# A change to a kernel

A Trainium2 kernel in raw Bass. Each change is traced through the code before it is run; then its result is given, and at the end why.

## The inputs

From the reference program:

~~~python
kernel_name = 'mk_macaron_d1_jaxref_r8_722041'
_drawn_inputs = setup_inputs
def setup_inputs(seed: int=0):
    np.random.seed(seed)
    _w = jnp.asarray
    def _L0_attn_setup():
        import jax, jax.numpy as jnp
        import numpy as np
        import math
        B, T, C = (4, 256, 128)
        H, DQK, DV = (16, 64, 64)
        key = jax.random.key(seed)
        k1, k2, k3, k4, k5 = jax.random.split(key, 5)
        x_q = jax.random.normal(k1, (B, T, C), dtype=jnp.float32)
        w_q = jax.random.normal(k2, (H, DQK, C), dtype=jnp.float32) / math.sqrt(C)
        w_k = jax.random.normal(k3, (H, DQK, C), dtype=jnp.float32) / math.sqrt(C)
        w_v = jax.random.normal(k4, (H, DV, C), dtype=jnp.float32) / math.sqrt(C)
        w_o = jax.random.normal(k5, (DV * H, C), dtype=jnp.float32) / math.sqrt(C)
        return {'x_q': x_q, 'w_q': w_q, 'w_k': w_k, 'w_v': w_v, 'w_o': w_o}
    _L0_attn_in = _L0_attn_setup()
    def _L0_ffn_setup():
        import jax, jax.numpy as jnp
        import numpy as np
        DIM = 128
        def _reference_tuple_inner(x, W_r, W_k, W_v, mu_r, mu_k):
            B, T, C = x.shape
            x_prev = jnp.concatenate([jnp.zeros((B, 1, C), x.dtype), x[:, :-1, :]], axis=1)
            xr = mu_r * x + (1.0 - mu_r) * x_prev
            xk = mu_k * x + (1.0 - mu_k) * x_prev
            r = jax.nn.sigmoid(jnp.einsum('btc,dc->btd', xr, W_r))
            k = jnp.einsum('btc,dc->btd', xk, W_k)
            k_act = jnp.square(jax.nn.relu(k))
            out = r * jnp.einsum('btc,dc->btd', k_act, W_v)
            new_state = x[:, -1, :]
            return (out, new_state)
        key = jax.random.key(seed)
        ks = jax.random.split(key, 6)
        B, T, C = (8, 256, DIM)
        x = jax.random.normal(ks[0], (B, T, C), dtype=jnp.float32)
        s = 1.0 / np.sqrt(C)
        W_r = jax.random.uniform(ks[1], (C, C), jnp.float32, -s, s)
        W_k = jax.random.uniform(ks[2], (C, C), jnp.float32, -s, s)
        W_v = jax.random.uniform(ks[3], (C, C), jnp.float32, -s, s)
        mu_r = jax.random.uniform(ks[4], (C,), jnp.float32)
        mu_k = jax.random.uniform(ks[5], (C,), jnp.float32)
        return {'x': x, 'W_r': W_r, 'W_k': W_k, 'W_v': W_v, 'mu_r': mu_r, 'mu_k': mu_k}
    _L0_ffn_in = _L0_ffn_setup()
    _d = {'L0_attn_x_q': _L0_attn_in['x_q'], 'L0_attn_w_q': _L0_attn_in['w_q'], 'L0_attn_w_k': _L0_attn_in['w_k'], 'L0_attn_w_v': _L0_attn_in['w_v'], 'L0_attn_w_o': _L0_attn_in['w_o'], 'L0_ffn_W_r': _L0_ffn_in['W_r'], 'L0_ffn_W_k': _L0_ffn_in['W_k'], 'L0_ffn_W_v': _L0_ffn_in['W_v'], 'L0_ffn_mu_r': _L0_ffn_in['mu_r'], 'L0_ffn_mu_k': _L0_ffn_in['mu_k']}
    _x0 = _d['L0_attn_x_q']
    _d['L0_attn_x_q'] = jax.random.normal(jax.random.fold_in(jax.random.key(seed), 1), (1, 2048, 128), dtype=_x0.dtype)
    del _x0
    return _d
def setup_inputs(seed=0):
    import zlib
    import numpy as np
    out = dict(_drawn_inputs(seed))
    spreads = {}
    factors = {'L0_ffn_W_r': 3.316, 'L0_ffn_mu_r': 6.571}
    for name, (base, spread) in spreads.items():
        noise = np.random.default_rng([zlib.crc32(name.encode()), seed]).standard_normal(out[name].shape)
        drawn = base * np.exp(spread * noise) if base else spread * noise
        out[name] = jnp.asarray(drawn.astype(out[name].dtype))
    for name, factor in factors.items():
        out[name] = (out[name] * factor).astype(out[name].dtype)
    return out
~~~

## The kernel

This version passes the check below. Parts that the changes do not touch are left out, as marked.

~~~python
import numpy as np
import concourse.bass as bass
from concourse import mybir
from contextlib import ExitStack
C = 128
T = 2048
H = 16
D = 64
PAIRS = H // 2
CH = 512
NC = T // CH
TB = 128
BPC = CH // TB
NT = T // TB
EPS = 1e-5
SCALE = D ** -0.5
POOL_FROM = 320
UNITS = [(c, j, max(0, j - BPC * c) * TB) for c in range(NC) for j in range(BPC * (c + 1))]
NU = len(UNITS)
LAST = [UNITS.index((c, BPC * (c + 1) - 1, CH - TB)) for c in range(NC)]
PIECES = [(c, b, a, k) for c in range(NC) for b in range(BPC) for a in range(2) for k in range(c + 1)]
NM = len(PIECES)
LEAD = 42
NP = 4
ST_RING = 3
KH, KL, QH, QL = range(4)
PROJ, MROW, SUMS, OUTP, RECIP, NORM = "proj", "mrow", "sums", "outp", "recip", "norm"
SIDE = {1: (SUMS, -1, 3, 0), 4: (MROW, 0, 2, 0), 6: (PROJ, 1, 0, 0), 7: (PROJ, 1, 0, 1),
        8: (PROJ, 1, 0, 2), 9: (OUTP, -1, 3, 0), 10: (SUMS, 0, 0, 0), 11: (PROJ, 1, 1, 0),
        13: (PROJ, 1, 1, 1), 14: (PROJ, 1, 1, 2), 16: (OUTP, 0, 0, 0), 17: (SUMS, 0, 1, 0),
        18: (PROJ, 1, 2, 0), 19: (PROJ, 1, 2, 1), 20: (MROW, 0, 3, 0), 21: (PROJ, 1, 2, 2),
        23: (OUTP, 0, 1, 0), 24: (MROW, 1, 0, 0), 25: (SUMS, 0, 2, 0), 32: (OUTP, 0, 2, 0),
        33: (MROW, 1, 1, 0), 34: (PROJ, 1, 3, 0), 35: (PROJ, 1, 3, 1), 37: (PROJ, 1, 3, 2)}
DVE_SIDE = {3: (RECIP, -1, 3, 0), 7: (NORM, -1, 3, 0), 12: (RECIP, 0, 0, 0), 14: (NORM, 0, 0, 0),
            19: (RECIP, 0, 1, 0), 21: (NORM, 0, 1, 0), 27: (RECIP, 0, 2, 0), 30: (NORM, 0, 2, 0)}
MAXIMA = {3: (2, 0), 19: (3, 0), 23: (0, 1), 31: (1, 1)}
LEAD_0 = 24
SIDE_0 = {u: s for u, s in SIDE.items() if s[1] >= 0 and s[:3] != (MROW, 0, 2)}
SIDE_0.update({0: (PROJ, 0, 3, 0), 1: (PROJ, 0, 3, 1), 2: (PROJ, 0, 3, 2), 9: (MROW, 0, 2, 0)})
MAXIMA_0 = {8: (2, 0), 19: (3, 0), 23: (0, 1), 31: (1, 1)}
def slots_of(p, steps, first=None):
    if p.i is None and p.n == 0:
        return first or {u: s for u, s in steps.items() if s[1] >= 0}
    if p.i is None:
        return {u: s for u, s in steps.items() if s[1] < 1}
    return steps
def pieces_in(p, u):
    def before(u):
        return min(LEAD_0 + 3 * u, LEAD + 2 * u) if p.i is None and p.n == 0 else LEAD + 2 * u
    return [(p, g) if g < NM else (p.ahead(1), g - NM) for g in range(before(u), before(u + 1))
            if g < NM or p.i is not None or p.n == 0]
PE_START = [("mean", 0), ("mean", 1), ("mean", 2), ("mean", 3), ("var", 0), ("var", 1), ("spread", 0),
            ("var", 2), ("spread", 1), ("var", 3), ("spread", 2), ("spread", 3), ("mixed", 0),
            ("mixed", 1), ("value", 0), ("mixed", 2), ("value", 1), ("mean", 4), ("mixed", 3),
            ("value", 2), ("mean", 5), ("var", 4), ("value", 3), ("spread", 4), ("var", 5),
            ("mean", 6), ("spread", 5), ("proj", 0, 0), ("var", 6), ("mean", 7), ("proj", 0, 1),
            ("spread", 6), ("var", 7), ("spread", 7), ("proj", 0, 2), ("proj", 1, 0), ("proj", 1, 1),
            ("proj", 1, 2), ("proj", 2, 0), ("max", 0, 4), ("proj", 2, 1), ("max", 4, 8),
            ("proj", 2, 2), ("max", 8, 12), ("mrow", 0), ("max", 12, 24), ("mrow", 1)]
ACT_START = [("square", 0), ("square", 1), ("square", 2), ("square", 3), ("deviation", 0),
             ("deviation", 1), ("deviation", 2), ("previous", 0), ("deviation", 3), ("previous", 1),
             ("weights",), ("nonlinear", 0), ("previous", 2), ("nonlinear", 1), ("previous", 3),
             ("nonlinear", 2), ("square", 4), ("nonlinear", 3), ("deviation", 4), ("square", 5),
             ("high", 0), ("deviation", 5), ("square", 6), ("proj", 0, 0), ("deviation", 6),
             ("high", 1), ("square", 7), ("proj", 0, 1), ("deviation", 7), ("high", 2),
             ("high", 3), ("proj", 0, 2), ("proj", 1, 0), ("proj", 1, 1), ("proj", 1, 2),
             ("proj", 2, 0), ("proj", 2, 1), ("proj", 2, 2), ("mrow", 0), ("mrow", 1)]
DVE_START = [("center", 0), ("center", 1), ("center", 2), ("center", 3), ("inverse", 0),
             ("inverse", 1), ("scale", 0), ("inverse", 2), ("scale", 1), ("mix", 0), ("inverse", 3),
             ("scale", 2), ("mix", 1), ("scale", 3), ("weights",), ("mix", 2), ("update", 0),
             ("mix", 3), ("update", 1), ("center", 4), ("update", 2), ("center", 5), ("inverse", 4),
             ("update", 3), ("scale", 4), ("inverse", 5), ("center", 6), ("low", 0), ("scale", 5),
             ("inverse", 6), ("proj", 0, 0), ("center", 7), ("low", 1), ("proj", 0, 1), ("scale", 6),
             ("inverse", 7), ("scale", 7), ("low", 2), ("low", 3), ("proj", 1, 0),
             ("proj", 1, 1), ("proj", 2, 0), ("max", 0, 4), ("proj", 2, 1), ("max", 4, 8),
             ("neg", 0), ("max", 8, 24), ("neg", 1)]
HALF = CH // 2
PE_LAST = [("mean", 0), ("mean", 1), ("var", 0), ("var", 1), ("spread", 0), ("spread", 1),
           ("mixed", 0), ("mixed", 1), ("value", 0), ("value", 1)]
ACT_LAST = [("square", 0), ("square", 1), ("deviation", 0), ("deviation", 1), ("previous", 0),
            ("previous", 1), ("nonlinear", 0), ("nonlinear", 1)]
DVE_LAST = [("center", 0), ("center", 1), ("inverse", 0), ("inverse", 1), ("scale", 0), ("scale", 1),
            ("mix", 0), ("mix", 1), ("update", 0), ("update", 1)]
END_FIRST = {0: 19, 1: 25, 2: 33}
PE_END = {0: ("mean",), 1: ("var",), 2: ("spread",), 4: ("mixed",), 5: ("value",)}
ACT_END = {1: ("deviation",), 4: ("gate",)}
DVE_END = {0: ("center", "square"), 1: ("inverse",), 2: ("scale", "previous", "mix"),
           4: ("relu2",), 5: ("update",)}
def end_steps(steps, u):
    return [(name, c) for c, u0 in END_FIRST.items() for name in steps.get(u - u0, ())]
class Pair:
    def __init__(self, n, i=None, eng=None, bases=None):
        self.n, self.i, self.eng, self.bases = n, i, eng, bases
    def ahead(self, k):
        return Pair(self.n + k, self.i, self.eng, self.bases)
    def parity(self):
        return self.n % 2
    def count(self, sem, per_pair, index, each=1):
        fixed = (per_pair * self.n + index + 1) * each
        if self.i is None:
            return fixed
        if sem.name not in self.bases:
            self.bases[sem.name] = self.eng.snap(self.i * (2 * per_pair * each))
        return self.bases[sem.name] + fixed
def wait(eng, sem, pair, per_pair, index, each=1):
    n = pair.count(sem, per_pair, index, each)
    if not (isinstance(n, int) and n <= 0):
        eng.wait_ge(sem, n)
def over_pairs(nc, eng, body):
    body(Pair(0))
    with eng.Fori(0, (PAIRS - 2) // 2) as i:
        bases = {}
        body(Pair(1, i, eng, bases))
        body(Pair(2, i, eng, bases))
    body(Pair(PAIRS - 1))
def macaron_kernel(nc, x_t, w_qkv, w_o, w_r, w_k, w_v, mu_r, mu_k, out_t):
    f32, f32r, bf16 = mybir.dt.float32, mybir.dt.float32r, mybir.dt.bfloat16
    ALU, ACT, AX = mybir.AluOpType, mybir.ActivationFunctionType, mybir.AxisListType
    ctx = ExitStack()
    with ctx:
        def sb(name, shape, dt=f32):
            return ctx.enter_context(nc.sbuf_tensor(name, shape, dt))
        def sem(name):
            return ctx.enter_context(nc.semaphore(name))
# ... lines 125 to 165 left out
        def piece_of(flat, n):
            return flat[:, n * CH:(n + 1) * CH]
        def span(i):
            if i < 3 * NC - 1:
                return chunk(i % NC), slice(0, CH)
            h = i - (3 * NC - 1)
            return (slice((NC - 1) * CH + h * HALF, (NC - 1) * CH + (h + 1) * HALF),
                    slice(h * HALF, (h + 1) * HALF))
        def norm_of(i):
            return i if i < NC else i + NC
        def xc(i):
            return piece_of(pflat, i % NC) if i < 2 * NC else piece_of(hflat, 0)
        def sq(i):
            return piece_of(pflat, 4 + i % 2) if i < 2 * NC else piece_of(hflat, 1)
        def mixed(i, n):
            if i >= NC:
                return piece_of(hflat, 2 + n)
            return piece_of(pflat, 6 + n) if i % 2 == 0 else (lrow, yraw)[n][:, :]
        def gate_of(i):
            return piece_of(aflat, i % 2) if i < NC else piece_of(lflat, 0)
        def act_of(i):
            return piece_of(aflat, 2 + i % 2) if i < NC else piece_of(lflat, 1)
        def relu_of(i):
            return rb[:, :] if i < NC else piece_of(lflat, 3)
        def gated(i):
            return yn[:, :] if i < NC else piece_of(lflat, 2)
        ps = ctx.enter_context(nc.psum_tensor("ps", [128, 8, CH], f32))
        misc = ps[:, 7, :]
        def bank_of(kind, p, c, k):
            early = kind == PROJ and p.i is None and p.n == 0 and c < NC - 1
            return ps[:, 4, :] if early and (3 * c + k) % 2 else misc
        def max_bank(p, g):
            early = p.i is None and p.n == 0 and g < LEAD_0
            return ((5, 6, 0, 1)[g % 4], 4) if early else (5 + g % 2, 2)
        def norm_bank(i):
            return i % NC if i < 2 * NC else 5 if i < 3 * NC else 0
        def mix_bank(i, n):
            return 4 + n if i < NC else 6 - n if i < 2 * NC else 1 - n
        def value_bank(i):
            return 6 if i < 2 * NC else 1
# ... lines 206 to 225 left out
        def chunk(c):
            return slice(c * CH, (c + 1) * CH)
        def slot_of(u):
            return u % NP
        def st_bank(tile):
            return tile % ST_RING
        @block.sync
        def _(sp):
# ... lines 234 to 242 left out
            def operands(p, c):
                s, par = c % 2, p.parity()
                wait(sp, s_hv, p, 12, 3 * c + 1)
                wait(sp, s_lo, p, 8, 2 * c + 1)
                wait(sp, s_st, p.ahead(-2), 2 * NU, 2 * NU - 1)
                wait(sp, s_st, p.ahead(-1), 2 * NU, 2 * LAST[c] + 1)
                key, query = par * NC + c, 2 * NC + c
                both = slice(key, query + 1, query - key)
                for a in range(2):
                    rows = slice(D * a, D * a + D)
                    for to, k_from, q_from in ((terms1[0:D], KH, QH), (terms1[D:128], KL, QH),
                                               (terms2[0:D], KH, QL)):
                        sp.dma_start(to[:, both, a, :].bitcast(f32),
                                     split[rows, s, k_from:q_from + 1:q_from - k_from, :].bitcast(f32))\
                            .then_inc(d_a[c], 16)
            def row_max(p, c):
                wait(sp, s_mr, p, NC, c)
                sp.dma_start(terms2[64:65, 2 * NC + c, :, :].rearrange("o a t -> o (a t)")
                             .rearrange("o (r t) -> o r t", t=TB).bitcast(f32),
                             mrow[:, :].bitcast(f32)).then_inc(d_m, 16)
            def spread(p, c):
                wait(sp, s_lr, p, NC, c)
                wait(sp, s_rc, p, NC, c - 1)
                for a in range(2):
                    sp.dma_start(rcol[D * a:D * a + D, :], lrow[D * a:D * a + 1, :]
                                 .rearrange("o (r t) -> o r t", t=8)).then_inc(d_l, 16)
                wait(sp, s_rc, p, NC, c)
                wait(sp, d_b, p, NC, c - 1, 32)
                sp.dma_start(irow[:, :].rearrange("o (r t) -> o r t", t=8), icol[:, :]).then_inc(d_i, 16)
                wait(sp, d_i, p, NC, c, 16)
                wait(sp, s_yn, p, NC, c - 1)
                for a in range(2):
                    sp.dma_start(rb[D * a:D * a + D, :], irow[0:1, a * CH:(a + 1) * CH]
                                 .unsqueeze(1).to_broadcast([1, D, CH])).then_inc(d_b, 16)
            zero = Pair(0)
            operands(zero, 0)
            operands(zero, 1)
            wait(sp, s_wl, zero, 1, 0)
            sp.dma_start(w_raw[:, :], w_qkv[1]).then_inc(d_w, 16)
            row_max(zero, 0)
            operands(zero, 2)
            row_max(zero, 1)
            operands(zero, 3)
            def body(p):
                more = p.i is not None or p.n < PAIRS - 1
                nxt = p.ahead(1)
                if more:
                    first = 1 + p.n if p.i is None else p.i * 2 + (1 + p.n)
                if more and p.n:
                    wait(sp, s_wl, p, 1, 0)
                    sp.dma_start(w_raw[:, :], w_qkv[bass.ds(first, 1), :, :].rearrange("o c n -> (o c) n"))\
                        .then_inc(d_w, 16)
                if p.n:
                    spread(p.ahead(-1), 3)
                if p.n:
                    row_max(p, 2)
                if more:
                    operands(nxt, 0)
                if not p.n:
                    row_max(p, 2)
                if more:
                    wait(sp, s_op, p.ahead(-1), NC, NC - 1)
                    sp.dma_start(wo[:, nxt.parity(), :],
                                 w_o.rearrange("(n r) c -> n r c", r=128)[bass.ds(first, 1), :, :]
                                 .rearrange("o r c -> (o r) c")).then_inc(d_wo, 16)
                spread(p, 0)
                if more:
                    operands(nxt, 1)
                spread(p, 1)
                row_max(p, 3)
                if more:
                    operands(nxt, 2)
                    row_max(nxt, 0)
                spread(p, 2)
                if more:
                    row_max(nxt, 1)
                    operands(nxt, 3)
            over_pairs(nc, sp, body)
            for i in range(2 * NC, 3 * NC + 1):
                xs, _ = span(i)
                sp.wait_ge(f_x, i - NC + 1)
                sp.dma_start(out_t[:, xs], x[:, xs]).then_inc(d_out, 16)
            sp.wait_ge(d_out, 16 * (NC + 1))
        @block.tensor
        def _(pe):
            def normal(step, i):
                xs, own = span(i)
                blocks = (own.stop - own.start) // TB
                if step == "mean":
                    if i < NC:
                        pe.wait_ge(d_in[i], 16)
                    elif i < 2 * NC:
                        pe.wait_ge(f_x, i - NC + 1)
                    else:
                        pe.wait_ge(s_xa, NC * (PAIRS - 1) + i - 2 * NC + 1)
                        if i == 2 * NC:
                            pe.wait_ge(s_rd, NM * PAIRS)
                        else:
                            pe.wait_ge(f_x, min(i - NC, 2 * NC - 1))
                    pe.matmul(ps[:, norm_bank(i), own], mean_w[:, :], x[:, xs],
                              start=True, stop=True).then_inc(l_mean, 1)
                elif step == "var":
                    pe.wait_ge(l_sq, i + 1)
                    for b in range(own.start // TB, own.start // TB + blocks):
                        col = own.start + b - own.start // TB
                        mm = pe.matmul(ps[:, norm_bank(i), col:col + 1], sq(i)[:, b * TB:(b + 1) * TB],
                                       mean_w[:, 0:1], start=True, stop=True)
                    mm.then_inc(l_var, 1)
                else:
                    pe.wait_ge(l_rs, i + 1)
                    for b in range(blocks):
                        t = BPC * i + b
                        to = own.start + b * TB
                        mm = pe.matmul(ps[:, norm_bank(i), to:to + TB],
                                       rinv[:, t:t + 1].to_broadcast([128, 128]), ident[:, :],
                                       start=True, stop=True)
                    mm.then_inc(l_sp, 1)
            def feed_forward(step, i):
                _, own = span(norm_of(i))
                if step == "mixed":
                    for n in range(2):
                        pe.wait_ge(f_mix, 2 * i + n + 1)
                        if 0 < i < NC:
                            pe.wait_ge((f_r, f_k)[n], i)
                        pe.matmul(ps[:, mix_bank(i, n), own], wf[:, n, :], mixed(i, n)[:, own],
                                  start=True, stop=True).then_inc(f_z, 1)
                else:
                    pe.wait_ge(f_ka, i + 1)
                    if i >= NC:
                        pe.wait_ge(f_r, i + 1)
                    elif i:
                        pe.wait_ge(f_g, i)
                    pe.matmul(ps[:, value_bank(i), own], wf[:, 2, :], act_of(i)[:, own], start=True, stop=True)\
                        .then_inc(f_v, 1)
            tasks = []
            def bank_free(bank):
                before = [t for t in tasks if bank_of(*t).offset == bank.offset]
                if before:
                    tasks.remove(before[0])
                    kind, p, c, k = before[0]
                    if kind == PROJ:
                        if k < 2:
                            wait(pe, s_lo, p, 8, 2 * c + k)
                        else:
                            wait(pe, s_hv, p, 12, 3 * c + 2)
                    else:
                        wait(pe, {MROW: s_mr, SUMS: s_lr, OUTP: s_xa}[kind], p, NC, c)
            def task(kind, p, c, k):
                bank = bank_of(kind, p, c, k)
                bank_free(bank)
                tasks.append((kind, p, c, k))
                if kind == PROJ:
                    if p.i is None and p.n == 0 and k == 0:
                        pe.wait_ge(l_hi, c + 1)
                        pe.wait_ge(l_lo, c + 1)
                    if c == 0 and k == 0:
                        wait(pe, s_wl, p, 1, 0)
                    if k < 2:
                        for n, (w, xx) in enumerate(((wh, xh), (wl, xh), (wh, xl))):
                            mm = pe.matmul(bank[:, :], w[:, k * 128:(k + 1) * 128], xx[:, chunk(c)],
                                           start=n == 0, stop=n == 2)
                    else:
                        for b in range(BPC):
                            t = BPC * c + b
                            for n, (w, xx) in enumerate(((wh, xh), (wl, xh), (wh, xl))):
                                mm = pe.matmul(bank[:, b * TB:(b + 1) * TB], xx[:, t * TB:(t + 1) * TB],
                                               w[:, 256:384], start=n == 0, stop=n == 2)
                    mm.then_inc(s_pj, 1)
                elif kind == MROW:
                    wait(pe, s_nm, p, NC, c)
                    pe.transpose(misc[0:8, 0:128], neg[:, c % 2, :], ident[:, :]).then_inc(s_mt, 1)
                elif kind == SUMS:
                    wait(pe, s_ac, p, NU, LAST[c])
                    wait(pe, s_pa, p, NU, LAST[c])
                    for a in range(2):
                        mm = pe.matmul(misc[D * a:D * a + D, :], ones[:, :], part[:, c % 2, a, :],
                                       start=True, stop=True)
                    mm.then_inc(s_sum, 1)
                else:
                    wait(pe, s_yn, p, NC, c)
                    wait(pe, d_wo, p, 1, 0, 16)
                    pe.matmul(misc[:, :], wo[:, p.parity(), :], yn[:, :], start=True, stop=True)\
                        .then_inc(s_op, 1)
# ... lines 426 to 439 left out
            def scores(p, u, a):
                c, j, off = UNITS[u]
                n = 2 * u + a
                if j == 0 and a == 0:
                    wait(pe, d_m, p, NC, c, 16)
                wait(pe, s_ex, p, 2 * NU, n - ST_RING if n >= ST_RING else n - 2)
                bank = ps[:, st_bank(n), :]
                blk = slice(j % BPC * TB, (j % BPC + 1) * TB)
                pe.matmul(bank[:, off:CH], terms1[:, p.parity() * NC + j // BPC, a, blk],
                          terms1[:, 2 * NC + c, a, off:CH], start=True, stop=False)
                pe.matmul(bank[:, off:CH], terms2[:, p.parity() * NC + j // BPC, a, blk],
                          terms2[:, 2 * NC + c, a, off:CH], start=False, stop=True).then_inc(s_st, 1)
# ... lines 452 to 467 left out
            for what, *rest in PE_START:
                if what in ("mean", "var", "spread"):
                    normal(what, rest[0])
                elif what in ("mixed", "value"):
                    if rest[0] == 0 and what == "mixed":
                        pe.wait_ge(d_c, 48)
                    feed_forward(what, rest[0])
# ... lines 475 to 479 left out
                elif what == "proj":
                    task(PROJ, zero, *rest)
                else:
                    task(MROW, zero, rest[0], 0)
            pe.wait_ge(s_set, 6)
            def end_step(step, c):
                if step in ("mixed", "value"):
                    feed_forward(step, NC + c)
                else:
                    normal(step, 2 * NC + c)
            def body(p):
                more = p.i is not None or p.n < PAIRS - 1
                side = slots_of(p, SIDE, SIDE_0)
                for u in range(NU):
                    pieces = pieces_in(p, u)
# ... lines 495 to 506 left out
                    if u in side:
                        kind, k, c, n = side[u]
                        task(kind, p.ahead(k), c, n)
                    if not more:
                        for step, c in end_steps(PE_END, u):
                            end_step(step, c)
                if more:
                    tasks.clear()
                    kind, k, c, n = SIDE[max(SIDE)]
                    tasks.append((kind, p.ahead(k), c, n))
            over_pairs(nc, pe, body)
            last = Pair(PAIRS - 1)
            weighted(last, NU - 2)
            weighted(last, NU - 1)
            task(SUMS, last, NC - 1, 0)
            for h in range(2):
                pe.wait_ge(s_yn, NC * PAIRS + h)
# ... lines 524 to 529 left out
        def _(act):
# ... lines 531 to 562 left out
                else:
                    step("gate", i)
                    act.wait_ge(f_z, 2 * i + 2)
                    relu = relu_of(i)[:, own]
                    if i >= 2:
                        act.wait_ge(f_v, i - 1 if i < NC else 2 * NC - 1)
                    if i:
                        act.wait_ge(f_ka, i if i < NC else 2 * NC - 1)
                    act.activation(relu, ps[:, mix_bank(i, 1), own], ACT.Relu).then_inc(f_k, 1)
                    act.wait_ge(f_k, i + 1)
                    act.activation(act_of(i)[:, own], relu, ACT.Square).then_inc(f_ka, 1)
            def split_weights(p):
                wait(act, d_w, p, 1, 0, 16)
                wait(act, s_pj, p.ahead(-1), 12, 11)
                act.activation(wh[:, :], w_raw[:, :], ACT.Copy).then_inc(s_wh, 1)
            def task(kind, p, c, k):
                bank = bank_of(kind, p, c, k)
                if kind == PROJ:
                    wait(act, s_pj, p, 12, 3 * c + k)
                    if k < 2:
                        if k == 0:
                            if c >= 2:
                                wait(act, d_a[c - 2], p, 1, 0, 96)
                            else:
                                wait(act, d_a[c + 2], p.ahead(-1), 1, 0, 96)
                        act.activation(split[:, c % 2, (QH, KH)[k], :], bank[:, :], ACT.Copy).then_inc(s_hv, 1)
                    else:
                        wait(act, s_pv, p.ahead(-2), NU, NU - 1)
                        v0 = p.parity() * NT + BPC * c
                        act.activation(vals[:, v0:v0 + BPC, :].rearrange("p b c -> p (b c)"), bank[:, :],
                                       ACT.Copy).then_inc(s_hv, 1)
                elif kind == MROW:
                    wait(act, s_mt, p, NC, c)
                    wait(act, d_m, p, NC, c - 1, 16)
                    act.activation(mrow[:, :], misc[0:8, 0:128], ACT.Copy).then_inc(s_mr, 1)
                elif kind == SUMS:
                    wait(act, s_sum, p, NC, c)
                    wait(act, d_l, p, NC, c - 1, 32)
                    act.activation(lrow[:, :], misc[:, :], ACT.Copy).then_inc(s_lr, 1)
                    wait(act, s_pv, p, NU, LAST[c])
                    wait(act, s_yn, p, NC, c - 1)
                    act.activation(yraw[:, :], ps[:, 3 + c % 2, :], ACT.Copy).then_inc(s_yr, 1)
            zero = Pair(0)
            act.wait_ge(s_set, 5)
            act.activation(warm[:, 0:1], eps[:, :], ACT.Sqrt)
            for what, *rest in ACT_START:
                if what == "weights":
                    split_weights(zero)
                elif what == "proj":
                    task(PROJ, zero, *rest)
                elif what == "mrow":
                    task(MROW, zero, rest[0], 0)
                else:
                    step(what, rest[0])
            def body(p):
                more = p.i is not None or p.n < PAIRS - 1
                side = slots_of(p, SIDE, SIDE_0)
                for u in range(NU):
                    c, j, off = UNITS[u]
                    wait(act, s_pv, p, NU, u - NP)
                    wait(act, s_ac, p, NU, u - NP)
                    wait(act, s_pa, p, NU, u - NP)
                    for a in range(2):
                        wait(act, s_st, p, 2 * NU, 2 * u + a)
                        act.activation(prob[:, slot_of(u), a, off:CH], ps[:, st_bank(2 * u + a), off:CH],
                                       ACT.Exp, scale=SCALE).then_inc(s_ex, 1)
                    if u in side:
                        kind, k, cc, n = side[u]
                        task(kind, p.ahead(k), cc, n)
                    if u == 4 and more:
                        split_weights(p.ahead(1))
                    if not more:
                        for what, c in end_steps(ACT_END, u):
                            step(what, (NC if what == "gate" else 2 * NC) + c)
            over_pairs(nc, act, body)
            act.activation(warm[:, 1:2], eps[:, :], ACT.Sqrt)
            for what, h in ACT_LAST:
                step(what, (3 * NC if what in ("square", "deviation") else 2 * NC) - 1 + h)
                if (what, h) == ("deviation", 1):
                    act.activation(warm[:, 2:3], eps[:, :], ACT.Tanh)
        @block.vector
        def _(dve):
            def step(what, i):
                norm = what in ("center", "square", "inverse", "scale", "low")
                xs, own = span(i if norm else norm_of(i))
                after_token = slice(1 + xs.start, 1 + xs.stop)
                if what == "center":
                    if i >= NC:
                        if i < 2 * NC:
                            dve.wait_ge(f_x, i - NC + 1)
                        else:
                            dve.wait_ge(s_xa, NC * (PAIRS - 1) + i - 2 * NC + 1)
                    dve.wait_ge(l_mean, i + 1)
                    dve.tensor_tensor(xc(i)[:, own], x[:, xs], ps[:, norm_bank(i), own], ALU.subtract)\
                        .then_inc(l_xc, 1)
                elif what == "square":
                    dve.wait_ge(l_xc, i + 1)
                    dve.tensor_tensor(sq(i), xc(i), xc(i), ALU.mult).then_inc(l_sq, 1)
                elif what == "inverse":
                    dve.wait_ge(l_std, i + 1)
                    n = (own.stop - own.start) // TB
                    dve.reciprocal(rinv[:, BPC * i:BPC * i + n], rinv[:, BPC * i:BPC * i + n])\
                        .then_inc(l_rs, 1)
                elif what == "scale":
                    dve.wait_ge(l_xc, i + 1)
                    dve.wait_ge(l_sp, i + 1)
                    if NC <= i < 2 * NC - 1:
                        dve.wait_ge(f_t, 2 * (i - NC) + 4)
                    dve.tensor_tensor(xn[:, after_token], xc(i)[:, own],
                                      ps[:, norm_bank(i), own], ALU.mult).then_inc(l_xn, 1)
                elif what == "low":
                    dve.wait_ge(l_hi, i + 1)
                    dve.tensor_tensor(xl[:, xs], xn[:, after_token], xh[:, xs].bitcast(f32), ALU.subtract).then_inc(l_lo, 1)
                elif what == "previous":
                    dve.wait_ge(l_xn, norm_of(i) + 1)
                    for n in range(2):
                        dve.tensor_scalar(mixed(i, n)[:, own], xn[:, xs], omu[:, n:n + 1],
                                          None, ALU.mult).then_inc(f_t, 1)
                elif what == "mix":
                    for n in range(2):
                        dve.wait_ge(f_t, 2 * i + n + 1)
                        dve.scalar_tensor_tensor(mixed(i, n)[:, own], xn[:, after_token],
                                                 mu[:, n:n + 1], mixed(i, n)[:, own], ALU.mult,
                                                 ALU.add)\
                            .then_inc(f_mix, 1)
                elif what == "relu2":
                    dve.wait_ge(f_z, 2 * i + 2)
                    dve.tensor_scalar(piece_of(lflat, 3), ps[:, mix_bank(i, 1), :], 0.0, None, ALU.max)\
                        .then_inc(f_k, 1)
                    dve.wait_ge(f_k, i + 1)
                    dve.tensor_tensor(act_of(i), piece_of(lflat, 3), ps[:, mix_bank(i, 1), :],
                                      ALU.mult).then_inc(f_ka, 1)
                else:
                    dve.wait_ge(f_v, i + 1)
                    dve.wait_ge(f_r, i + 1)
                    if i:
                        dve.wait_ge(f_x, min(i, 2 * NC - 1))
                    dve.scalar_tensor_tensor(gated(i)[:, own], gate_of(i)[:, own], 1.0,
                                             ps[:, value_bank(i), own], ALU.add, ALU.mult)\
# ... lines 702 to 705 left out
            def split_weights(p):
                wait(dve, s_wh, p, 1, 0)
                wait(dve, s_pj, p.ahead(-1), 12, 11)
                dve.tensor_tensor(wl[:, :], w_raw[:, :], wh[:, :].bitcast(f32), ALU.subtract)\
                    .then_inc(s_wl, 1)
            def task(kind, p, c, k):
                if kind == PROJ and k < 2:
                    wait(dve, s_hv, p, 12, 3 * c + k)
                    if k == 0:
                        if c >= 2:
                            wait(dve, d_a[c - 2], p, 1, 0, 96)
                        else:
                            wait(dve, d_a[c + 2], p.ahead(-1), 1, 0, 96)
                    dve.tensor_tensor(split[:, c % 2, (QL, KL)[k], :], bank_of(kind, p, c, k)[:, :],
                                      split[:, c % 2, (QH, KH)[k], :].bitcast(f32),
                                      ALU.subtract).then_inc(s_lo, 1)
                elif kind == RECIP:
                    wait(dve, d_l, p, NC, c, 32)
                    wait(dve, d_i, p, NC, c - 1, 16)
                    dve.reciprocal(icol[:, :], rcol[:, :]).then_inc(s_rc, 1)
                elif kind == NORM:
                    wait(dve, d_b, p, NC, c, 32)
                    wait(dve, s_yr, p, NC, c)
                    wait(dve, s_op, p, NC, c - 1)
                    dve.tensor_tensor(yn[:, :], yraw[:, :], rb[:, :], ALU.mult).then_inc(s_yn, 1)
                elif kind == OUTP:
                    wait(dve, s_op, p, NC, c)
                    wait(dve, s_xa, p, NC, c - NC)
                    dve.tensor_tensor(x[:, chunk(c)], x[:, chunk(c)], misc[:, :], ALU.add).then_inc(s_xa, 1)
            def piece(p, g):
                c, b, a, k = PIECES[g]
                width = CH if k < c else (b + 1) * TB
                wait(dve, s_mx, p, NM, g)
                dve.tensor_reduce(most[:, c % 2, 4 * a + b, k:k + 1], ps[:, max_bank(p, g)[0], 0:width], AX.X,
                                  ALU.max).then_inc(s_rd, 1)
            def maxima(p, c):
                wait(dve, s_rd, p, NM, max(g for g in range(NM) if PIECES[g][0] == c))
                wait(dve, s_mt, p, NC, c - 2)
                dve.tensor_reduce(neg[:, c % 2, :], most[:, c % 2, :, 0:c + 1], AX.X, ALU.max,
                                  negate=True).then_inc(s_nm, 1)
            def sums(p, u):
                c, j, off = UNITS[u]
                if j == 0 or u == LAST[c]:
                    return
                s, s0 = slot_of(u), slot_of(u - 1)
                wait(dve, s_ex, p, 2 * NU, 2 * u + 1)
                if j >= BPC * c:
                    wait(dve, s_mk, p, NT, BPC * c + j % BPC)
                if j == 1:
                    wait(dve, s_sum, p, NC, c - 2)
                    if off:
                        dve.tensor_copy(part[:, c % 2, :, 0:off], prob[:, s0, :, 0:off])
                    dve.tensor_tensor(part[:, c % 2, :, off:POOL_FROM], prob[:, s0, :, off:POOL_FROM],
                                      prob[:, s, :, off:POOL_FROM], ALU.add).then_inc(s_ac, 2)
                else:
                    wait(dve, s_ac, p, NU, u - 1)
                    dve.tensor_tensor(part[:, c % 2, :, off:POOL_FROM], part[:, c % 2, :, off:POOL_FROM],
                                      prob[:, s, :, off:POOL_FROM], ALU.add)\
                        .then_inc(s_ac, 2 if u == LAST[c] - 1 else 1)
            zero = Pair(0)
            dve.memset(vz[:, 0:1], 0.0)
            dve.wait_ge(s_set, 5)
            dve.tensor_copy(identb[:, :], ident[:, :])
            for what, *rest in DVE_START:
                if what == "weights":
                    split_weights(zero)
                elif what == "max":
                    for g in range(*rest):
                        piece(zero, g)
                elif what == "neg":
                    maxima(zero, rest[0])
                elif what == "proj":
                    task(PROJ, zero, *rest)
                else:
                    step(what, rest[0])
                if (what, rest) == ("center", [NC - 1]):
                    dve.wait_ge(d_x, 32)
                    dve.tensor_scalar(omu[:, :], mu[:, :], -1.0, 1.0, ALU.mult, ALU.add)\
                        .then_inc(s_omu, 1)
            def end_step(what, c):
                norm = what in ("center", "square", "inverse", "scale")
                step(what, (2 * NC if norm else NC) + c)
            def side(p, u, more):
                for steps in (slots_of(p, SIDE, SIDE_0), slots_of(p, DVE_SIDE)):
                    if u in steps:
                        kind, k, c, n = steps[u]
                        task(kind, p.ahead(k), c, n)
                if u in slots_of(p, MAXIMA, MAXIMA_0):
                    c, k = slots_of(p, MAXIMA, MAXIMA_0)[u]
                    maxima(p.ahead(k), c)
                if u == 4 and more:
                    split_weights(p.ahead(1))
                if not more:
                    for what, c in end_steps(DVE_END, u):
                        end_step(what, c)
            def body(p):
                more = p.i is not None or p.n < PAIRS - 1
                for u in range(NU):
                    pieces = pieces_in(p, u)
                    for ahead, g in pieces[:1]:
                        piece(ahead, g)
                    if u:
                        side(p, u - 1, more)
                    for ahead, g in pieces[1:]:
                        piece(ahead, g)
                    if u and u % 2 == 0:
                        sums(p, u - 2)
                        sums(p, u - 1)
                sums(p, NU - 2)
                sums(p, NU - 1)
                side(p, NU - 1, more)
            over_pairs(nc, dve, body)
            last = Pair(PAIRS - 1)
            c = NC - 1
            halves = [slice(h * HALF, (h + 1) * HALF) for h in range(2)]
            wait(dve, s_sum, last, NC, c)
            wait(dve, s_pv, last, NU, NU - 1)
            wait(dve, s_op, last, NC, c - 1)
            for h, own in enumerate(halves):
                dve.reciprocal(rb[:, own], misc[:, own]).then_inc(s_rc, 1)
                wait(dve, s_rc, last, NC, c + h)
                dve.tensor_tensor(yn[:, own], ps[:, 3 + c % 2, own], rb[:, own], ALU.mult)\
                    .then_inc(s_yn, 1)
            for h, own in enumerate(halves):
                xs, _ = span(3 * NC - 1 + h)
                wait(dve, s_op, last, NC, c + h)
                dve.tensor_tensor(x[:, xs], x[:, xs], ps[:, 2 + h, own], ALU.add).then_inc(s_xa, 1)
            for what, h in DVE_LAST:
                end_step(what, c + h)
        @block.gpsimd
        def _(pool):
            pool.memset(ident[:, :], 0.0).then_inc(s_pool, 1)
            pool.memset(above[:, :], 0.0).then_inc(s_pool, 1)
            pool.memset(ones[:, :], 1.0).then_inc(s_set, 1)
            pool.memset(mean_w[:, :], 1.0 / C).then_inc(s_set, 1)
            pool.memset(eps[:, :], EPS).then_inc(s_set, 1)
            pool.wait_ge(s_pool, 2)
            pool.wait_ge(s_set, 1)
            pool.affine_select(out=ident[:, :], in_=ident[:, :], compare_op=ALU.not_equal, fill=1.0,
                               base=0, pattern=[[-1, 128]], channel_multiplier=1).then_inc(s_set, 1)
            pool.affine_select(out=above[:, :], in_=above[:, :], compare_op=ALU.is_ge, fill=-1e30,
                               base=0, pattern=[[-1, 128]], channel_multiplier=1).then_inc(s_set, 1)
            pool.wait_ge(s_set, 5)
            pool.memset(terms2[64:65, 0:2 * NC, :, :].bitcast(f32), 1.0).then_inc(s_set, 1)
            pool.wait_ge(s_set, 6)
            def body(p):
                for u in range(NU):
                    c, j, off = UNITS[u]
                    s, s0 = slot_of(u), slot_of(u - 1)
                    lo = max(off, POOL_FROM)
                    if j >= BPC * c:
                        wait(pool, s_ex, p, 2 * NU, 2 * u + 1)
                        pool.tensor_tensor(gate[:, u:u + 1], ones[:, 0:1], ones[:, 0:1], ALU.add)
                        diag = prob[:, s, :, off:off + TB]
                        pool.affine_select(out=diag, in_=diag, compare_op=ALU.is_ge, fill=0.0, base=0,
                                           pattern=[[0, 2], [1, TB]], channel_multiplier=-1)\
                            .then_inc(s_mk, 1)
                    if j == 0:
                        continue
                    wait(pool, s_ex, p, 2 * NU, 2 * u + 1)
# ... lines 866 to 876 left out
def kernel(**inputs):
# ... lines 878 to 880 left out
    def a(name):
        return np.asarray(inputs["L0_" + name])
    def pairs(w):
        return w.reshape(PAIRS, 2 * D, C).transpose(0, 2, 1)
# ... lines 885 to 893 left out
    args = [nc.dram_tensor(k, v.shape, _mybir.dt.from_np(v.dtype), kind="ExternalInput").ap()
            for k, v in arrays.items()]
    args.append(nc.dram_tensor("out_t", (C, T), _mybir.dt.float32, kind="ExternalOutput").ap())
# ... lines 897 to 901 left out
~~~

## The check

Each version is built for the chip and then run in the instruction-level simulator with its race detector on. The run must end, and the outputs must be finite and agree with the reference within bounds. A version can fail by a data race, a semaphore race, a deadlock, NaN or inf, wrong values, a read of memory that it has not written, or a refusal by the build. The simulator fills memory that was never written with NaN and refuses most reads of bytes that still belong to an earlier tile.

## Change 1, to the kernel above

~~~diff
--- before.py
+++ after.py
@@ -25,25 +25,27 @@
 ST_RING = 3
 KH, KL, QH, QL = range(4)
 PROJ, MROW, SUMS, OUTP, RECIP, NORM = "proj", "mrow", "sums", "outp", "recip", "norm"
-SIDE = {1: (SUMS, -1, 3, 0), 4: (MROW, 0, 2, 0), 6: (PROJ, 1, 0, 0), 7: (PROJ, 1, 0, 1),
-        8: (PROJ, 1, 0, 2), 9: (OUTP, -1, 3, 0), 10: (SUMS, 0, 0, 0), 11: (PROJ, 1, 1, 0),
-        13: (PROJ, 1, 1, 1), 14: (PROJ, 1, 1, 2), 16: (OUTP, 0, 0, 0), 17: (SUMS, 0, 1, 0),
-        18: (PROJ, 1, 2, 0), 19: (PROJ, 1, 2, 1), 20: (MROW, 0, 3, 0), 21: (PROJ, 1, 2, 2),
-        23: (OUTP, 0, 1, 0), 24: (MROW, 1, 0, 0), 25: (SUMS, 0, 2, 0), 32: (OUTP, 0, 2, 0),
-        33: (MROW, 1, 1, 0), 34: (PROJ, 1, 3, 0), 35: (PROJ, 1, 3, 1), 37: (PROJ, 1, 3, 2)}
-DVE_SIDE = {3: (RECIP, -1, 3, 0), 7: (NORM, -1, 3, 0), 12: (RECIP, 0, 0, 0), 14: (NORM, 0, 0, 0),
-            19: (RECIP, 0, 1, 0), 21: (NORM, 0, 1, 0), 27: (RECIP, 0, 2, 0), 30: (NORM, 0, 2, 0)}
+SIDE = {1: (SUMS, -1, 3, 0), 4: (MROW, 0, 2, 0), 5: (PROJ, 1, 0, 0), 6: (PROJ, 1, 0, 1),
+        8: (PROJ, 1, 0, 2), 9: (PROJ, 1, 1, 0), 10: (OUTP, -1, 3, 0), 11: (SUMS, 0, 0, 0),
+        12: (PROJ, 1, 1, 1), 14: (PROJ, 1, 1, 2), 16: (OUTP, 0, 0, 0), 17: (SUMS, 0, 1, 0),
+        18: (PROJ, 1, 2, 0), 20: (MROW, 0, 3, 0), 21: (PROJ, 1, 2, 1), 22: (PROJ, 1, 2, 2),
+        24: (OUTP, 0, 1, 0), 25: (SUMS, 0, 2, 0), 26: (MROW, 1, 0, 0), 32: (OUTP, 0, 2, 0),
+        33: (PROJ, 1, 3, 0), 34: (MROW, 1, 1, 0), 35: (PROJ, 1, 3, 1), 36: (PROJ, 1, 3, 2)}
+DVE_SIDE = {3: (RECIP, -1, 3, 0), 7: (NORM, -1, 3, 0), 13: (RECIP, 0, 0, 0), 15: (NORM, 0, 0, 0),
+            19: (RECIP, 0, 1, 0), 22: (NORM, 0, 1, 0), 27: (RECIP, 0, 2, 0), 30: (NORM, 0, 2, 0)}
 MAXIMA = {3: (2, 0), 19: (3, 0), 23: (0, 1), 31: (1, 1)}
 LEAD_0 = 24
 SIDE_0 = {u: s for u, s in SIDE.items() if s[1] >= 0 and s[:3] != (MROW, 0, 2)}
-SIDE_0.update({0: (PROJ, 0, 3, 0), 1: (PROJ, 0, 3, 1), 2: (PROJ, 0, 3, 2), 9: (MROW, 0, 2, 0)})
-MAXIMA_0 = {8: (2, 0), 19: (3, 0), 23: (0, 1), 31: (1, 1)}
+SIDE_0.update({1: (PROJ, 0, 3, 0), 2: (PROJ, 0, 3, 1), 3: (PROJ, 0, 3, 2), 10: (MROW, 0, 2, 0)})
+MAXIMA_0 = {9: (2, 0), 19: (3, 0), 23: (0, 1), 31: (1, 1)}
 def slots_of(p, steps, first=None):
     if p.i is None and p.n == 0:
         return first or {u: s for u, s in steps.items() if s[1] >= 0}
     if p.i is None:
         return {u: s for u, s in steps.items() if s[1] < 1}
     return steps
+def split_slot(p):
+    return 4 if p.i is None and p.n == 0 else 2
 def pieces_in(p, u):
     def before(u):
         return min(LEAD_0 + 3 * u, LEAD + 2 * u) if p.i is None and p.n == 0 else LEAD + 2 * u
@@ -312,9 +314,9 @@
                 row_max(p, 3)
                 if more:
                     operands(nxt, 2)
-                    row_max(nxt, 0)
                 spread(p, 2)
                 if more:
+                    row_max(nxt, 0)
                     row_max(nxt, 1)
                     operands(nxt, 3)
             over_pairs(nc, sp, body)
@@ -629,7 +631,7 @@
                     if u in side:
                         kind, k, cc, n = side[u]
                         task(kind, p.ahead(k), cc, n)
-                    if u == 4 and more:
+                    if u == split_slot(p) and more:
                         split_weights(p.ahead(1))
                     if not more:
                         for what, c in end_steps(ACT_END, u):
@@ -793,7 +795,7 @@
                 if u in slots_of(p, MAXIMA, MAXIMA_0):
                     c, k = slots_of(p, MAXIMA, MAXIMA_0)[u]
                     maxima(p.ahead(k), c)
-                if u == 4 and more:
+                if u == split_slot(p) and more:
                     split_weights(p.ahead(1))
                 if not more:
                     for what, c in end_steps(DVE_END, u):
~~~

### Trace

1. The hunks in order.
- `SIDE`: new unit slots for projections, row maxima, sums and outputs through `misc` (bank 7).
- `DVE_SIDE`: RECIP 0 goes 12→13, NORM 0 14→15, NORM 1 21→22.
- `SIDE_0` and `MAXIMA_0`: pair 0's PROJ(0,3,·) moves to 1,2,3, MROW(0,2) to 10, maxima(2,0) to 9.
- `split_slot`: the split of `w_raw` into `wh`, `wl` moves to slot 2, staying at 4 in pair 0, on both ACT and DVE.
- sync `body`: `row_max(nxt, 0)` follows `spread(p, 2)`; it touches `d_m`, `mrow` and `terms2` row 64.
No shape, buffer or semaphore is new. The lines of PE's `body` that place pieces, scores and weighted are left out, as is `weighted`.

2. Are all tasks still present, and in counting order? NU = 40, LAST = 3, 11, 23, 39. PROJ(1) runs at 5,6,8 / 9,12,14 / 18,21,22 / 33,35,36, increasing in 3c+k, as `s_pj`, `s_hv` and `s_lo` need. MROW runs 4 (c2), 20 (c3), 26 (next c0), 34 (next c1). SUMS runs 1,11,17,25 and OUTP 10,16,24,32. `SIDE_0` drops 1, 4 and 10, then its update fills 1,2,3,10; no kept key is overwritten. The set is complete.

3. Is `misc` freed before each new writer? `bank_free` waits for the reader of the previous task, built from the same traced order. After MROW at 4, PROJ at 5 waits `s_mr`. After PROJ k=2 at 8, PROJ at 9 waits `s_hv`. After OUTP at 10, SUMS at 11 waits `s_xa`; DVE supplies it in `side(p, 10)` during its unit 11, after only the first piece of unit 11 and sums to unit 9. SUMS at 25 after OUTP at 24 has the same shape. No wait asks for something queued behind itself in the printed code.

4. What about the seam between bodies? `tasks.clear()` keeps `SIDE[max(SIDE)]`, now key 36, (PROJ,1,3,2), still the last task. Inside the loop the traced pair for that entry is the fixed Pair(1), so on i = 1 its `s_hv` threshold, 24, is already stale. The real cover is `scores`: unit 0 waits `s_ex` with index n-2 = -2, the previous pair's n = 78, and ACT reaches that exp in unit 39, after its copy in slot 36. ScalarE is a strict FIFO, and that count follows the copy. SUMS at unit 1 is thus ordered behind the bank read.

5. Can the weights be overwritten too early at slot 2? ACT waits `wait(act, s_pj, p.ahead(-1), 12, 11)` with p meaning the next pair, hence the current pair's last projection, issued at slot 36 of the previous body. DVE repeats that wait and adds `s_wh`. In pair 0 the last projection is at slot 3 and the split at 4, so PE gets there first. Had pair 0 used slot 2, ACT would wait for slot 3 ahead of its own slot 3 copy; `split_slot` returns 4 there.

6. Does `d_w` arrive for slot 2? In the middle body p = 3, sync first waits `s_wl` for pair 3, incremented in body 2, then loads pair 4. What precedes it is `operands(nxt, 3)` of body 2, needing `s_hv`, `s_lo` from slot 35 and `s_st` of unit 39. None of those depends on body 3. ACT stalls at unit 2 at worst. PE's PROJ at 5 waits `s_wl`, incremented by DVE in unit 3; in pair 0 by `side(p, 4)` in unit 5, after one piece that PE places by unit 5 if pieces lead the unit.

7. The `split` ring. PROJ(1,0,0) at 5 waits `d_a[2]` of the current pair, and PROJ(1,1,0) at 9 waits `d_a[3]`, both issued by the previous body or, for pair 0, by the opening sequence. That opening `operands(zero, 3)` needs PROJ(0,3,1), slot 2 on ACT and unit 3 on DVE. PROJ(1,2,0) at 18 needs `d_a[0]` of next, sent after slot 6. PROJ(1,3,0) at 33 needs `d_a[1]` of next, sent after `spread(p, 0)` and slot 12. Each is earlier by a wide gap.

8. Pair 0 maxima. `before(8)` = min(48, 58) = 48, so pieces 24..47 are in units 0..7. `maxima` at slot 9 runs in DVE unit 10; MROW at PE slot 10 waits `s_nm`. Before it, DVE `side(9)` does PROJ(1,1,0), whose ACT copy is at slot 9. `row_max(p, 2)` then feeds `scores` at unit 12 through `d_m`. Sync has only `operands(nxt, 0)` in front, closed by slot 6. Pieces of c = 3 start at unit 8 and need `d_a[3]`, already independent of that unit.

9. Could the moved `row_max(nxt, 0)` form a cycle? ACT's MROW(1,1) at 34 waits `d_m` of (next, 0). Sync must finish `spread(p, 2)` first: `s_lr` from ACT slot 25, `s_rc` from DVE slot 27, `d_b` and `s_yn` of c = 1 from slot 22. All precede 34. The next pair's `maxima` at 23 has pieces 0..7 from units 19..22; MROW at 26 is later. For (next, 1), pieces 8..23 end at unit 30, maxima is at 31 and MROW at 34. Two `d_m` transfers never overlap, since MROW(1,1) waits the first before `s_mr`. `terms2` row 64 of c = 0 was last read by scores of unit 3, before the transpose at 26 that leads to `s_mr`.

10. Sums, reciprocals, outputs. SUMS(0) at 11 reads `part` 0; the c = 2 rewrite at unit 13 waits `s_sum` of c = 0. Its copy of bank 3 is on ACT at 11, and `weighted`, whose guard is unseen, reaches c = 2 at about unit 14. RECIP at 13 waits `d_l`, which follows `s_lr` from 11. Sync also waits `s_op` of (-1,3), PE slot 10, before `spread(p, 0)`; no return edge. NORM at 15 waits `d_b`, `s_yr` and `s_op` of slot 10; OUTP at PE 16 waits `s_yn` from DVE unit 16. NORM(1) at 22 precedes OUTP at 24. SUMS(1) at 17 rewrites `yraw` after `s_yn` of slot 15.

11. Row 3 and the next operands. `row_max(p, 3)` sits behind `spread(p, 1)`, needing slots 17 and 19; MROW(0,3) is at 20 and scores of c = 3 start at 24. `operands(nxt, 2)` needs slot 21 and scores of unit 23, while next-pair pieces of c = 2 begin at unit 31.

12. The last pair. END_FIRST[1] = 25: PE `mean` waits `s_xa` for c = 1. OUTP(0,1) is now PE slot 24, its DVE add runs in unit 25 as `side(24)`, and nothing in it needs PE's unit 25. For c = 2, OUTP is at 32 and the end step at 33, unchanged. No PROJ or split runs in this pair.

13. Weighing: every moved task keeps its semaphore wait, counts stay monotone, and no cycle appears. The riskiest new access is the overwrite of `wh` and `wl` at slot 2, closed by `wait(act, s_pj, p.ahead(-1), 12, 11)` and its DVE twin. The residual risk is in the left-out PE unit body. The forecast is a pass.

Verdict before the run: it passes the check (chance of passing: 90 in 100).

### Result

The version passed the check.

## Why change 1 passed

A near version deadlocked:

~~~text
DeadlockException: Deadlock detected!
simulate(): machine quiescent with 22 timeline(s) still parked — deadlock:
  core 0 I-103: parked on SemWait { wait: SyncWait { sync_type: semaphore, id: 143, ant_name: Some("s_hv"), wait_mode: sem_ge_imm, wait_value: Some(14), wait_reg: None }, receive_overhead_ns: 0 }
  core 0 I-1181: parked on SemWait { wait: SyncWait { sync_type: semaphore, id: 151, ant_name: Some("s_rd"), wait_mode: sem_ge_imm, wait_value: Some(35), wait_reg: None }, receive_overhead_ns: 29 }
[cut]
~~~

From that version to this one:

~~~diff
--- before.py
+++ after.py
@@ -37,5 +37,5 @@
 LEAD_0 = 24
 SIDE_0 = {u: s for u, s in SIDE.items() if s[1] >= 0 and s[:3] != (MROW, 0, 2)}
-SIDE_0.update({1: (PROJ, 0, 3, 0), 2: (PROJ, 0, 3, 1), 4: (PROJ, 0, 3, 2), 10: (MROW, 0, 2, 0)})
+SIDE_0.update({1: (PROJ, 0, 3, 0), 2: (PROJ, 0, 3, 1), 3: (PROJ, 0, 3, 2), 10: (MROW, 0, 2, 0)})
 MAXIMA_0 = {9: (2, 0), 19: (3, 0), 23: (0, 1), 31: (1, 1)}
 def slots_of(p, steps, first=None):
@@ -45,4 +45,6 @@
         return {u: s for u, s in steps.items() if s[1] < 1}
     return steps
+def split_slot(p):
+    return 4 if p.i is None and p.n == 0 else 2
 def pieces_in(p, u):
     def before(u):
@@ -630,5 +632,5 @@
                         kind, k, cc, n = side[u]
                         task(kind, p.ahead(k), cc, n)
-                    if u == 2 and more:
+                    if u == split_slot(p) and more:
                         split_weights(p.ahead(1))
                     if not more:
@@ -794,5 +796,5 @@
                     c, k = slots_of(p, MAXIMA, MAXIMA_0)[u]
                     maxima(p.ahead(k), c)
-                if u == 2 and more:
+                if u == split_slot(p) and more:
                     split_weights(p.ahead(1))
                 if not more:
~~~

The easiest place to break was pair 0, where the last projection of pair 0 itself runs inside `body`. `split_weights(p.ahead(1))` waits `wait(act, s_pj, p.ahead(-1), 12, 11)`, which for pair 0 means `s_pj` at 12, reached only by (PROJ, 0, 3, 2). `return 4 if p.i is None and p.n == 0 else 2`, with that projection at slot 3, keeps the split behind it.

In the near version the projection is at slot 4 and both splits are at slot 2. ACT stops after unit 2 with `s_pj` at 11. DVE in unit 3 has reduced piece 33, then stops in `side(p, 2)` before pieces 34 and 35. Unit 4 starts with piece 36, since `before(4)` is 36. The parked `s_rd` wait for 35 is likely PE's, because piece 36 takes the bank that piece 34 used. PE therefore never reaches slot 4. The `s_hv` wait for 14 matches sync's `operands(nxt, 0)`, 12 + 1 + 1, a victim. The message does not name the engines. Rule, from the code: a wait must not stand ahead of work that its producer needs. Later pairs are safe at 2, since their last projection ran at slot 36 of the previous body.

The trace in hindsight. The forecast was right. Step 5 decided it: it named the slot-2 hazard in pair 0 and the line that removes it, without following PE, ACT and DVE round the cycle. Step 6 on unit 5 ("if pieces lead the unit") and step 10 ("about unit 14") rested on left-out lines. The pass settles for the simulator that pair 0's splits at 4 and the unseen PE order do not hang or race. It settles nothing about the chip, which was not run.

To carry over. When a step is moved to an earlier slot in a peeled first iteration, find the slot where that iteration issues the work that the step's wait names. Then check that no other engine needs the waiting queue before that slot.
